# A change to a kernel

A Trainium2 kernel in raw Bass. Each change is traced through the code before it is run; then its result is given, and at the end why.

## The inputs

From the reference program:

~~~python
kernel_name = 'mk_metaformer_d2_conv_nchw128_r2_36a2cf'
~~~

The reference program's inputs, by name, type and shape:

~~~text
x: float32 [4, 64, 128, 128]
L0_conv_s_ll: float32 [64]
L0_conv_s_lh: float32 [64]
L0_conv_s_hl: float32 [64]
L0_conv_s_hh: float32 [64]
L0_conv_w1: float32 [64, 256]
L0_conv_b1: float32 [64]
L0_conv_w2: float32 [256, 64]
L0_conv_b2: float32 [256]
L0_ffn_gate_w: float32 [32, 64]
L0_ffn_gate_b: float32 [32]
L0_ffn_weight1: float32 [32, 65, 256]
L0_ffn_weight2: float32 [32, 257, 64]
L1_conv_w_ud: float32 [64, 64, 9]
L1_conv_w_du: float32 [64, 64, 9]
L1_conv_w_lr: float32 [64, 64, 9]
L1_conv_w_rl: float32 [64, 64, 9]
L1_ffn_router_w: float32 [64, 8]
L1_ffn_router_b: float32 [8]
L1_ffn_expert_w: float32 [8, 64, 64]
L1_ffn_expert_b: float32 [8, 64]
~~~

## The kernel

This version passes the check below. Parts that the changes do not touch are left out, as marked.

~~~python
import numpy as np
import concourse.bass as bass
from concourse import mybir
from contextlib import ExitStack
F32 = mybir.dt.float32
F32R = mybir.dt.float32r
BF16 = mybir.dt.bfloat16
U32 = mybir.dt.uint32
ACT = mybir.ActivationFunctionType
ALU = mybir.AluOpType
AXX = mybir.AxisListType.X
P = 128
B, C, H, W = 4, 64, 128, 128
HP, WP = H // 2, W // 2
JR = 4
N = JR * W
NG = HP // JR
CHUNKS = NG * B
# ... lines 19 to 24 stand in the diff
PAD = 8
SENTINEL = 2.0
EPS_C, EPS_T = 1e-6, 1e-5
def back(k, u, steps, unroll):
    return k + (u - steps) // unroll, (u - steps) % unroll
def valid(k, u, unroll, total):
    return not isinstance(k, int) or 0 <= k * unroll + u < total
def wait(engine, sem, count):
    if not isinstance(count, int) or count > 0:
        engine.wait_ge(sem, count)
def settle(engine, sem):
    engine.sem_inc(sem, 1)
def pipelined(engine, step, total, unroll, lag, tail=0, head=1):
    for t in range(head * unroll):
        step(t // unroll, t % unroll)
    with engine.Fori(head, total // unroll - tail) as k:
        for u in range(unroll):
            step(k, u)
    for t in range(total - tail * unroll, total + lag):
        step(t // unroll, t % unroll)
# ... lines 45 to 48 left out
class Chain:
    def __init__(self, engine, sem, base=0, count=0):
        self.engine, self.sem, self.base, self.count = engine, sem, base, count
    def __call__(self, instruction):
        self.count += 1
        instruction.then_inc(self.sem, 1)
        self.engine.wait_ge(self.sem, self.base + self.count)
def bcast(ap, axis, count):
    out = ap.unsqueeze(axis)
    shape = list(out.shape)
    shape[axis] = count
    return out.to_broadcast(shape)
class Mem:
    def __init__(self, nc, ctx, phase):
        self.nc, self.ctx, self.phase = nc, ctx, phase
    def sb(self, name, shape, dt=F32):
        return self.ctx.enter_context(self.nc.sbuf_tensor(f"{self.phase}_{name}", shape, dt))
    def ps(self, name, shape=(P, 512), dt=F32):
        return self.ctx.enter_context(self.nc.psum_tensor(f"{self.phase}_{name}", list(shape), dt))
    def sem(self, name):
        return self.ctx.enter_context(self.nc.semaphore(f"{self.phase}_{name}"))
    def sems(self, name, n):
        return [self.sem(f"{name}{i}") for i in range(n)]
MIX_LOADS = 2 + 12 + 1 + 2
def load_mixture(sp, g, a):
    def load(dst, src):
        sp.dma_start(dst, src, allow_slow_non_contiguous=True).then_inc(g.mix_loaded, 16)
# ... lines 76 to 81 left out
class Views:
    def __init__(self, tensor, at):
        self.tensor, self.at = tensor, at
    def take(self, *shape, parts=P):
# ... lines 86 to 94 left out
def setup_block0(nc, g, a):
    with ExitStack() as ctx:
        m = Mem(nc, ctx, "su")
        w1n = m.sb("w1n", [C, 4, 2, C])
        w2n = m.sb("w2n", [P, 4, C + 1])
        s4 = m.sb("s4", [P, 4])
        gwn = m.sb("gwn", [E0, 2, C])
# ... lines 102 to 108 stand in the diff
        psB = m.ps("psB")
        loaded, ident_ready, const_ready = m.sem("loaded"), m.sem("ident"), m.sem("const")
        turned, gate_blocks, gate_centred = m.sem("turned"), m.sem("gblk"), m.sem("gcen")
        rec_ready, rec_turned, exp_ready, chain, done = (
            m.sem("rec"), m.sem("recT"), m.sem("es"), m.sem("chain"), m.sem("done"))
        g.setup_sems = [loaded, ident_ready, const_ready, turned, gate_blocks, gate_centred, rec_ready, rec_turned,
                        exp_ready, chain, done]
        NL = 2 * 8 + 1 + 4 + 1
        with nc.Block() as block:
            @block.sync
            def _(sp):
                def load(dst, src):
                    sp.dma_start(dst, src, allow_slow_non_contiguous=True).then_inc(loaded, 16)
                for h in range(2):
                    part = slice(h * C, h * C + C)
                    load(w1n[:, :, h], a["w1"].rearrange("o (j c) -> o j c", j=4))
                    load(gwn[:, h], a["gate_w"])
                    load(w2n[part, :, 0:C], a["w2"].rearrange("(j c) o -> c j o", j=4))
# ... lines 127 to 133 stand in the diff
                sp.wait_ge(loaded, 16 * NL)
            @block.gpsimd
            def _(pool):
                pool.memset(g.ident, 0.0).then_inc(ident_ready, 1)
                pool.wait_ge(ident_ready, 1)
                pool.affine_select(out=g.ident, in_=g.ident, compare_op=ALU.not_equal, fill=1.0,
                                   base=0, pattern=[[-1, P]], channel_multiplier=1).then_inc(ident_ready, 1)
            @block.vector
            def _(dve):
                link = Chain(dve, chain)
                link(dve.memset(g.J[:], 0.0))
                dve.memset(g.J[0:C, 0:C], 1.0 / C)
                dve.memset(g.J[C:P, C:P], 1.0 / C)
# ... lines 147 to 154 stand in the diff
                dve.wait_ge(ident_ready, 2)
                dve.tensor_tensor(g.Cm[:], g.ident, g.J[:], ALU.subtract).then_inc(const_ready, 1)
                dve.wait_ge(loaded, 16 * NL)
                dve.scalar_tensor_tensor(tmp[:, 0], w2n[:, 1], sg[:], w2n[:, 0], ALU.mult, ALU.add)
# ... lines 159 to 165 stand in the diff
                                           psG[h * C:h * C + C, 0:E0])
                last.then_inc(gate_blocks, 1)
                dve.wait_ge(exp_ready, 1)
                link(dve.tensor_scalar(es[:], es[:], 0.5, None, ALU.mult))
                dve.tensor_tensor(es[:, 1:2], es[:, 1:2], sg[:], ALU.mult)
                link(dve.tensor_tensor(es[:, 3:4], es[:, 3:4], sg[:], ALU.mult))
                T = psT[:, 0:4 * C].rearrange("p (j o) -> p j o", j=4)
                dve.tensor_scalar(tmp[:, 0, 0:C], T[:, 0], es[:, 0:1], None, ALU.mult)
                link(dve.tensor_scalar(tmp[:, 1, 0:C], T[:, 2], es[:, 2:3], None, ALU.mult))
                dve.scalar_tensor_tensor(tmp[:, 2, 0:C], T[:, 1], es[:, 1:2], tmp[:, 0, 0:C], ALU.mult, ALU.add)
                link(dve.scalar_tensor_tensor(tmp[:, 3, 0:C], T[:, 3], es[:, 3:4], tmp[:, 1, 0:C],
                                              ALU.mult, ALU.add))
# ... lines 178 to 185 stand in the diff
            def _(act):
                act.wait_ge(loaded, 16 * NL)
                act.activation(es[:], s4[:], ACT.Exp).then_inc(exp_ready, 1)
            @block.tensor
            def _(pe):
                pe.wait_ge(ident_ready, 2)
                pe.wait_ge(loaded, 16 * NL)
                for j in range(4):
                    pe.transpose(psT[:, j * C:j * C + C], w1n[:, j].rearrange("o h c -> o (h c)"), g.ident[0:C, 0:C])
# ... lines 195 to 442 stand in the diff
        v = Views(g.X, 0)
        e2 = [v.take(TOK + PAD), v.take(TOK + PAD)]
        v = Views(g.X, g.small_at)
        gath, xcg = v.take(2, K0, C), v.take(2, K0, C)
        sqg = gath
# ... lines 448 to 455 left out
        mean, var, pooled = v.take(2, K0), v.take(2, K0), v.take(2, C)
# ... lines 457 to 459 left out
        rows = m.sb("rows", [P, 2, K0], U32)
        psw, pso, psp, psh, pst = (m.ps(n) for n in ("psw", "pso", "psp", "psh", "pst"))
        chain, swap_ready, swapped, biased, exped, packed, swapped2, rows_ready, gathered = (
            m.sem(n) for n in ("chain", "swr", "sw", "nb", "exp", "pk", "sw2", "rows", "gath"))
        indexed, vln, vexp, pooled_r, poolT, pT_r, hid_r, hT_r, out_r, oT_r, outT_r, done = (
            m.sem(n) for n in ("mi", "vln", "vexp", "pool", "poolT", "pT", "hid", "hT", "out", "oT", "outT", "dn"))
        pair_of = [g.E[:, 0:TOK], g.E[:, TOK + PAD:2 * TOK + PAD]]
        padded = [g.E[:, 0:TOK + PAD], g.E[:, TOK:2 * TOK + PAD]]
        data_of = [e2[0][:, 0:TOK], e2[1][:, PAD:TOK + PAD]]
        with nc.Block() as block:
            @block.vector
            def _(dve):
                link = Chain(dve, chain)
                link(dve.memset(g.D[:], 0.0))
                for q in range(4):
                    part = slice(q * E0, q * E0 + E0)
                    dve.memset(hpc[part], float(P * (q % 2)))
                    for p in range(2):
# ... lines 478 to 495 left out
                dve.tensor_scalar(nb, nb, g.gate_b[:], None, ALU.add).then_inc(biased, 1)
# ... lines 497 to 508 left out
                dve.tensor_scalar(own[:, :, K0:2 * K0], jf, hpc, None, ALU.add).then_inc(packed, 1)
# ... lines 510 to 535 left out
                dve.tensor_scalar(var, var, 1.0 / C, None, ALU.mult).then_inc(vln, 1)
# ... lines 537 to 544 left out
                for p in range(2):
                    dve.tensor_tensor(pair_of[p], pair_of[p], data_of[p], ALU.subtract).then_inc(done, 1)
# ... lines 547 to 558 left out
                last.then_inc(done, 1)
                dve.wait_ge(done, 3)
            @block.scalar
            def _(act):
                load_ln_exp(nc, act)
                act.wait_ge(biased, 1)
                for p in range(2):
                    act.activation(own[:, p, 0:K0], mx[:, p], ACT.Exp, bias=nb[:, p:p + 1]).then_inc(exped, 1)
# ... lines 567 to 571 left out
                act.activation(var, var, ACT.Ln, bias=g.eps[:, 1:2]).then_inc(vexp, 1)
                act.wait_ge(vexp, 1)
                act.activation(var, var, ACT.Exp, scale=-0.5).then_inc(vexp, 1)
# ... lines 575 to 578 left out
            def _(pool):
                pool.wait_ge(rows_ready, 1)
                for p in range(2):
                    for i in range(K0):
                        pool.indirect_dma_start(
                            out=gath[:, p, i, :], out_offset=None,
                            in_=g.x1tok.rearrange("b j w (h c) -> (b j w h) c", h=2),
                            in_offset=bass.IndirectOffsetOnAxis(ap=rows[:, p, i:i + 1], axis=0),
                        ).then_inc(gathered, 16)
            @block.tensor
            def _(pe):
# ... lines 590 to 602 left out
                for e in range(E0):
                    for t in range(2):
                        at = (t * E0 + e) * B
# ... lines 606 to 622 left out
def apply_and_first_scan(nc, g, a):
# ... lines 624 to 626 left out
    with ExitStack() as ctx:
        m = Mem(nc, ctx, "af")
        sq_hi, sq_lo, Jr = m.sb("sqh", [P, N], F32R), m.sb("sql", [P, N], F32R), g.Jr
        dl, vv = m.ps("dl"), m.ps("vv")
        xc = [m.ps(f"xc{b}") for b in range(B)]
        ps = [m.ps(f"ps{r}") for r in range(2)]
        xin, x2_out = m.sems("xin", B), m.sems("x2o", B)
        s = {n: m.sem(n) for n in ("delta", "x2", "centred", "squared", "var", "lnv", "rstd", "normed")}
        s.update(zip(("hi", "full", "lo", "conv"), g.scan_sems[0][:4]))
        s.update(zip(("high", "parts"), g.setup_sems[0:2]))
# ... lines 637 to 643 left out
        def sq(n):
# ... lines 645 to 652 left out
        with nc.Block() as block:
            @block.sync
            def _(sp):
                def load(k, b, buf):
                    wait(sp, x2_out[b], k * 16)
                    settle(sp, g.settled)
                    wait(sp, s["centred"], k * B + b - B + 1)
                    sp.dma_start(buf[b], g.x1s[bass.ds(k * B + b, 1)].rearrange("t p n -> p (t n)")
                                 ).then_inc(xin[b], 16)
# ... lines 662 to 679 left out
            def _(pe):
# ... lines 681 to 696 left out
                def centre(k, b, buf):
# ... lines 698 to 705 left out
                def variance(n):
                    wait(pe, s["lnv"], n)
                    wait(pe, s["high"], n + 1)
                    pe.matmul(vv[:], Jr[:], sq_hi[:], start=True, stop=False)
                    wait(pe, s["parts"], n + 1)
                    pe.matmul(vv[:], Jr[:], sq_lo[:], start=False, stop=True).then_inc(s["var"], 1)
# ... lines 712 to 743 left out
            def _(pool):
                for n in range(CHUNKS):
                    pool.wait_ge(s["squared"], n + 1)
                    wait(pool, s["var"], n)
                    pool.wait_ge(s["high"], n + 1)
                    pool.tensor_tensor(sq_lo[:], sq(n), sq_hi[:].bitcast(F32), ALU.subtract).then_inc(s["parts"], 1)
            @block.vector
            def _(dve):
# ... lines 752 to 771 left out
                def norm(k, b, n):
                    kk, bb = back(k, b, 1, B)
                    wait(dve, s["rstd"], n + 1)
                    at = bb * HP * WP + kk * (JR * WP)
# ... lines 776 to 791 left out
def scan_weights(nc, g, a, passes, in_x):
    with ExitStack() as ctx:
# ... lines 794 to 797 left out
        ident = v.take(P) if in_x else m.sb("id", [P, P])
        loads = 16 * 2 * len(passes)
        psa, psb = ([m.ps(f"{n}{i}") for i in range(2)] for n in ("a", "b"))
        loaded, idr, turned, copied, chain, done, pads = g.weight_sems
        A8 = 8
        def blocks(t, pi):
            Tv = t.rearrange("p (d po c) -> p d po c", d=ND, po=2)
            rows = slice(pi * C, pi * C + C)
# ... lines 806 to 810 left out
            def _(sp):
                for i in passes:
                    w = ("w_ud", "w_du", "w_lr", "w_rl")[i]
                    for h in range(2):
                        sp.dma_start(wn[i][:, h], a[w].rearrange("o c t -> o (c t)")).then_inc(loaded, 16)
                sp.wait_ge(loaded, loads)
# ... lines 817 to 828 left out
            def _(act):
                for n in range(len(passes)):
                    act.wait_ge(turned, n + 1)
                    wait(act, done, n - 1)
                    act.activation(wf[n % 2][:, 0:A8], psa[n % 2][:].rearrange("p (t c) -> p t c", t=A8), ACT.Copy)
                    act.activation(wf[n % 2][:, A8], psb[n % 2][:, 0:C], ACT.Copy).then_inc(copied, 1)
# ... lines 835 to 860 left out
def scan_pass(nc, g, a, i):
    vertical, reverse, turn = i < 2, i % 2 == 1, i == 1
    with ExitStack() as ctx:
        m = Mem(nc, ctx, f"s{i}")
        ps = [m.ps(f"ps{r}") for r in range(2)]
# ... lines 866 to 878 left out
        with nc.Block() as block:
            if i in (1, 2):
                @block.sync
                def _(sp):
                    for sem in g.scan_sems[1 - i % 2]:
                        sp.sem_clear(sem)
                    if i == 2:
                        load_mixture(sp, g, a)
            @block.tensor
            def _(pe):
                def step(k, r):
# ... lines 890 to 906 left out
            def _(dve):
# ... lines 908 to 912 left out
                def step(n):
# ... lines 914 to 967 left out
def top2_mixture(nc, g, a, y_out):
    G2 = 2 * E1
    BLOCKS = 6
    ROWS = BLOCKS * G2
    TILES = N // P
    TW = P + G2
# ... lines 974 to 976 left out
    PAIRS = CHUNKS // 2
# ... lines 978 to 980 left out
    with ExitStack() as ctx:
# ... lines 982 to 985 left out
        bhi, bias = m.sb("bhi", [ROWS, 2 * C], F32R), m.sb("bias", [ROWS, 2 * C], F32R)
# ... lines 987 to 994 left out
        xh, xl, Cmr = m.sb("xh", [P, N], F32R), m.sb("xl", [P, N], F32R), m.sb("Cmr", [P, P], F32R)
# ... lines 996 to 1016 left out
        def xview(t, i):
            k, u = divmod(t, 2)
            at = (2 * u + i) * HP * WP + k * (JR * WP)
# ... lines 1020 to 1026 left out
        def now(t):
            return 0 <= t < PAIRS
        with nc.Block() as block:
            @block.sync
            def _(sp):
# ... lines 1032 to 1035 left out
                def copy_tokens(t, i):
                    n = 2 * t + i
                    wait(sp, s["xcs"], n + 1)
                    wait(sp, s["z"], (n - 3) * EP)
                    for h in range(2):
                        for half in range(2):
                            sp.dma_start(nd[t % 2][i][half * C:half * C + C, h, :],
                                         nS[t % 2][i][h * C:h * C + C]).then_inc(nd_in[t % 2][i], 16)
# ... lines 1044 to 1069 left out
            def _(pe):
                pe.wait_ge(prep_done, 1)
                def centre(t, i):
                    n = 2 * t + i
                    wait(pe, s["xparts"], n + 1)
                    wait(pe, s["readA"], n)
                    pe.matmul(bankA[:], Cmr[:], xh[:], start=True, stop=False)
                    pe.matmul(bankA[:], Cmr[:], xl[:], start=False, stop=True).then_inc(s["centred"], 1)
                def tiles(t, i):
                    n = 2 * t + i
                    wait(pe, s["xcs"], n + 1)
                    for bank, t0, done, free in order:
# ... lines 1082 to 1084 left out
                        for v in range(2):
                            at = (t0 + v) * P
# ... lines 1087 to 1098 left out
                def broadcast(t, q):
# ... lines 1100 to 1103 left out
                    for h in range(2):
                        at = h * E1 + 2 * ep
# ... lines 1106 to 1140 left out
            def _(act):
# ... lines 1142 to 1154 left out
                def read_tiles(t, i):
# ... lines 1156 to 1159 left out
                    for bank, t0, done, free in order:
                        wait(act, s[done], n + 1)
                        rows = (i * TILES + t0) * 2
                        tv = bank[:, 0:2 * TW].rearrange("p (t x) -> p t x", t=2)
# ... lines 1164 to 1173 left out
                def rstd(t):
                    act.activation(LV[:], V[:], ACT.Ln, bias=g.eps[:, 1:2], scale=1.0 / C).then_inc(s["lnv"], 1)
                    wait(act, s["gates"], t - 1)
                    act.wait_ge(s["lnv"], t + 1)
                    act.activation(R[t % 2][:], LV[:], ACT.Exp, scale=-0.5).then_inc(s["rstd"], 1)
# ... lines 1179 to 1206 left out
            def _(pool):
                def x3(t, i):
                    wait(pool, x2_in[t % 2][i], (t // 2) * 16 + 16)
                    xv = xview(t, i).rearrange("p v (j w) -> p v j w", j=JR)
                    pool.tensor_tensor(xv, natural(x2[t % 2][i][:]), xv, ALU.add).then_inc(s["x3"], 1)
                def low_part(t, i):
                    wait(pool, s["xhigh"], 2 * t + i + 1)
                    pool.tensor_tensor(xl[:].rearrange("p (v n) -> p v n", v=2), xview(t, i),
                                       xh[:].rearrange("p (v n) -> p v n", v=2).bitcast(F32), ALU.subtract
                                       ).then_inc(s["xparts"], 1)
                def scale(t):
                    wait(pool, s["rstd"], t + 1)
                    wait(pool, s["logits"], 4 * t + 4)
                    pool.tensor_tensor(L[:], L0[:], over(R[t % 2][:]), ALU.mult).then_inc(s["logits_used"], 1)
# ... lines 1221 to 1223 left out
                def weigh(t):
# ... lines 1225 to 1228 left out
                    pool.tensor_tensor(F1[:], F1[:], EX[:], ALU.mult).then_inc(s["weighed"], 1)
                def split(t):
# ... lines 1231 to 1242 left out
                    pool.tensor_tensor(gp[u][:, :, 2], gp[u][:, :, 1].bitcast(F32), none, ALU.add).then_inc(s["gates"], 1)
# ... lines 1244 to 1261 left out
            def _(dve):
# ... lines 1263 to 1285 left out
                def z_of(t, q):
                    i, ep = divmod(q, EP)
                    wait(dve, s["bcast"], t * UNITS + q + 1)
# ... lines 1289 to 1291 left out
                    dve.tensor_tensor(Z[q % 4][:], pg[q % 2][:].rearrange("p (h n) -> p h n", h=2), nd[t % 2][i][:],
                                      ALU.mult).then_inc(s["z"], 1)
# ... lines 1294 to 1300 left out
                def choose(t, n):
# ... lines 1302 to 1309 left out
                    elif n == 1:
                        before(1)
                        dve.tensor_tensor(L[:], L[:], over(m1[:]), ALU.subtract).then_inc(s["shifted"], 1)
# ... lines 1313 to 1365 left out
def metaformer_kernel(nc, a, out):
    g = Shared()
    with ExitStack() as ctx:
        m = Mem(nc, ctx, "g")
        g.x1s = nc.dram_tensor("x1s", [CHUNKS, P, N], F32).ap()
        g.x1tok = nc.dram_tensor("x1tok", [B, HP, W, P], F32).ap()
        g.x2s = nc.dram_tensor("x2s", [CHUNKS, P, N], F32).ap()
# ... lines 1373 to 1379 stand in the diff
        g.weight_sems = [m.sem(f"w_{n}") for n in ("ld", "id", "tn", "cp", "ch", "dn", "pads")]
# ... lines 1381 to 1389 stand in the diff
        g.W1, g.W2 = v.take(E0, HID), v.take(E0, 2, C)
        g.ident, g.Alow, g.Brec, g.Gc = v.take(P), v.take(2, C), v.take(2, P), v.take(2 * E0)
        g.w2bias = v.take(C, parts=E0)
        g.small_at = v.at
        with ExitStack() as early:
            me = Mem(nc, early, "g")
            g.E = me.sb("E", [P, 2 * TOK + PAD])
# ... lines 1397 to 1433 left out
~~~

## The check

Each version is built for the chip and then run in the instruction-level simulator with its race detector on. The run must end, and the outputs must be finite and agree with the reference within bounds. A version can fail by a data race, a semaphore race, a deadlock, NaN or inf, wrong values, a read of memory that it has not written, or a refusal by the build. The simulator fills memory that was never written with NaN and refuses most reads of bytes that still belong to an earlier tile.

## Change 1, to the kernel above

~~~diff
--- before.py
+++ after.py
@@ -19,6 +19,7 @@
 SLOT = B * HP * WP
 TOK = HP * W
 E0, HID, K0 = 32, 256, 8
+XBUFS = 10
 E1 = 8
 TAPS = 9
 ND = 5
@@ -102,7 +103,7 @@
         es = m.sb("es", [P, 4])
         sg = m.sb("sg", [P, 1])
         tmp = m.sb("tmp", [P, 4, C + 1])
-        bcomb = m.sb("bcomb", [P, 2, C + 1])
+        bcomb = m.sb("bcomb", [P, 2, 2, C])
         gtb = m.sb("gtb", [P, 2 * E0])
         psT = m.ps("psT")
         psG = m.ps("psG")
@@ -127,7 +128,7 @@
                     load(w2n[part, :, C:C + 1], a["b2"].rearrange("(j c o) -> c j o", j=4, o=1))
                     for j, s in enumerate(("s_ll", "s_lh", "s_hl", "s_hh")):
                         load(s4[part, j:j + 1], a[s].rearrange("(c o) -> c o", o=1))
-                load(g.b1[:], a["b1"].rearrange("(c o) -> c o", o=1))
+                load(g.b1[0:C], a["b1"].rearrange("(c o) -> c o", o=1))
                 for q in range(4):
                     load(g.gate_b[q * E0:q * E0 + E0, :], a["gate_b"].rearrange("(e o) -> e o", o=1))
                 load(g.w2bias, a["weight2"][:, HID:HID + 1, :].rearrange("e h o -> e (h o)"))
@@ -147,8 +148,7 @@
                 dve.memset(g.eps[:, 0:1], EPS_C)
                 dve.memset(g.eps[:, 1:2], EPS_T)
                 dve.memset(gtb[:], 0.0)
-                for low in g.lowS:
-                    dve.memset(low[C:C + 1], 1.0)
+                dve.memset(g.b1[C:P], 0.0)
                 dve.memset(g.E[:, TOK:TOK + PAD], SENTINEL)
                 dve.memset(sg[0:C], 1.0)
                 link(dve.memset(sg[C:P], -1.0))
@@ -159,7 +159,8 @@
                 link(dve.scalar_tensor_tensor(tmp[:, 1], w2n[:, 3], sg[:], w2n[:, 2], ALU.mult, ALU.add))
                 dve.tensor_tensor(tmp[:, 2], tmp[:, 0], tmp[:, 1], ALU.add)
                 link(dve.tensor_tensor(tmp[:, 3], tmp[:, 0], tmp[:, 1], ALU.subtract))
-                dve.tensor_scalar(bcomb[:], tmp[:, 2:4], 0.5, None, ALU.mult).then_inc(rec_ready, 1)
+                dve.tensor_scalar(g.b2c[:], tmp[:, 2:4, C], 0.5, None, ALU.mult)
+                dve.tensor_scalar(bcomb[:], bcast(tmp[:, 2:4, 0:C], 2, 2), 0.5, None, ALU.mult).then_inc(rec_ready, 1)
                 dve.wait_ge(turned, 1)
                 for h in range(2):
                     last = dve.tensor_copy(gtb[h * C:h * C + C, h * E0:h * E0 + E0],
@@ -178,8 +179,7 @@
                 dve.tensor_tensor(g.Alow[:, 0], tmp[:, 2, 0:C], tmp[:, 3, 0:C], ALU.add)
                 link(dve.tensor_tensor(g.Alow[:, 1], tmp[:, 2, 0:C], tmp[:, 3, 0:C], ALU.subtract))
                 dve.wait_ge(rec_turned, 1)
-                link(dve.tensor_copy(g.Brec[0:C + 1],
-                                     psB[0:C + 1, 0:2 * P].rearrange("p (v c) -> p v c", v=2)))
+                link(dve.tensor_copy(g.Brec, psB[:, 0:2 * P].rearrange("p (v c) -> p v c", v=2)))
                 dve.wait_ge(gate_centred, 1)
                 link(dve.tensor_copy(g.Gc, psG[:, 256:256 + 2 * E0]))
             @block.scalar
@@ -195,248 +195,248 @@
                 pe.transpose(psG[:, 0:E0], gwn[:].rearrange("e h c -> e (h c)"), g.ident[0:E0, 0:E0]).then_inc(turned, 1)
                 pe.wait_ge(rec_ready, 1)
                 for v in range(2):
-                    last = pe.transpose(psB[0:C + 1, v * P:v * P + P], bcomb[:, v], g.ident)
+                    last = pe.transpose(psB[:, v * P:v * P + P], bcomb[:, v].rearrange("p r c -> p (r c)"), g.ident)
                 last.then_inc(rec_turned, 1)
                 pe.wait_ge(const_ready, 1)
                 pe.wait_ge(gate_blocks, 1)
                 pe.matmul(psG[:, 256:256 + 2 * E0], g.Cm[:], gtb[:], start=True, stop=True,
                           ).then_inc(gate_centred, 1)
 def wavelet_mixer(nc, g, a):
-    U = 8
-    S_VAR, S_LOW, S_REC, S_TOK, S_TVAR = 1, 2, 3, 4, 5
-    AHEAD = 2
-    LAG = S_TVAR + 1
+    AHEAD = 3
+    LAG = 5
+    PAIRS = CHUNKS // 2
     with ExitStack() as ctx:
         m = Mem(nc, ctx, "wm")
         xc = [m.ps("xc0"), m.ps("xc1")]
-        vl, rec, tc, tt, lg, tv = (m.ps(n) for n in ("vl", "rec", "tc", "tt", "lg", "tv"))
-        xin, x1_out, tok_out = m.sems("xin", U), m.sems("x1o", U), m.sems("tko", 4)
+        va, rec, tc, tt, lg, tv = (m.ps(n) for n in ("va", "rec", "tc", "tt", "lg", "tv"))
+        xin, x1_out, tok_out = m.sems("xin", XBUFS), m.sems("x1o", XBUFS), m.sems("tko", 4)
         s = {n: m.sem(n) for n in (
             "centred", "squared", "var", "lnv", "rstd", "normed", "low", "low_s", "rec", "x1",
-            "high", "parts", "xhigh", "xparts", "x1high", "x1parts", "tcentred", "tsquared", "tturned", "tcopied", "logits", "tvar", "tln", "trstd", "glog")}
-        xh, xl, x1h, x1l, sq_hi, sq_lo = (m.sb(n, [P, N], F32R) for n in ("xh", "xl", "x1h", "x1l", "sqh", "sql"))
-        Jr, Cmr, exact_ready = g.Jr, m.sb("Cmr", [P, P], F32R), m.sem("exact")
+            "high", "parts", "xhigh", "xparts", "tcentred", "tsquared", "tturned", "tcopied", "logits", "tvar",
+            "tln")}
+        s.update(zip(("trstd", "glog"), g.scan_sems[1][4:6]))
+        exact_ready = m.sem("exact")
+        xh, xl = ([m.sb(f"{n}{i}", [P, N], F32R) for i in range(2)] for n in ("xh", "xl"))
+        sq_hi, sq_lo, Jr, Cmr = m.sb("sqh", [P, N], F32R), m.sb("sql", [P, N], F32R), g.Jr, m.sb("Cmr", [P, P], F32R)
         xr, sq, rr, nn, lowS, tsq, ts, trs = g.xr, g.sq, g.rr, g.nn, g.lowS, g.tsq, g.ts, g.trs
         x_src = a["x"].rearrange("b c (j t) w -> b t c j w", t=2)
         tok_dst = g.x1tok.rearrange("b j w x -> b w j x")
+        steps = range(CHUNKS + LAG)
+        def now(c):
+            return 0 <= c < CHUNKS
+        def buf(c):
+            return xr[c % XBUFS]
         with nc.Block() as block:
             @block.sync
             def _(sp):
-                def load(k, u):
-                    wait(sp, x1_out[u], k * 16)
-                    settle(sp, g.settled)
-                    wait(sp, s["logits"], k * U + u - U + 1)
-                    wait(sp, s["tturned"], k * U + u - U + 1)
-                    rows = k * (JR * U // B) + (u // B) * JR
+                def load(c):
+                    wait(sp, x1_out[c % XBUFS], c // XBUFS * 16)
+                    wait(sp, s["tturned"], c - XBUFS + 1)
+                    wait(sp, s["logits"], (c - XBUFS) // 2 * 2 + 2)
                     for t in range(2):
-                        sp.dma_start(xr[u][t * C:t * C + C].rearrange("p (j w) -> p j w", j=JR),
-                                     x_src[u % B, t][:, bass.ds(rows, JR), :]).then_inc(xin[u], 16)
+                        sp.dma_start(buf(c)[t * C:t * C + C].rearrange("p (j w) -> p j w", j=JR),
+                                     x_src[c % B, t][:, c // B * JR:c // B * JR + JR, :]).then_inc(xin[c % XBUFS], 16)
                 def load_experts(q):
-                    e = slice(q * E0 // U, (q + 1) * E0 // U)
+                    e = slice(q * E0 // 8, (q + 1) * E0 // 8)
                     sp.dma_start(g.W1[0:C + 1, e], a["weight1"][e].rearrange("e d h -> d e h")
                                  ).then_inc(g.experts_loaded, 16)
                     for t in range(2):
                         sp.dma_start(g.W2[:, e, t, :], a["weight2"][e, t * P:t * P + P, :].rearrange(
                             "e p o -> p e o")).then_inc(g.experts_loaded, 16)
-                def step(k, u):
-                    kk, uu = back(k, u, -AHEAD, U)
-                    if valid(kk, uu, U, CHUNKS):
-                        load(kk, uu)
-                    if isinstance(k, int) and k == 0:
-                        load_experts(u)
-                    k3, u3 = back(k, u, S_REC, U)
-                    if valid(k3, u3, U, CHUNKS):
-                        wait(sp, s["x1"], k3 * U + u3 + 1)
-                        sp.dma_start(g.x1s[bass.ds(k3 * U + u3, 1)].rearrange("t p n -> p (t n)"),
-                                     xr[u3]).then_inc(x1_out[u3], 16)
-                    k4, u4 = back(k, u, S_TOK, U)
-                    if valid(k4, u4, U, CHUNKS):
-                        wait(sp, s["tcopied"], k4 * U + u4 + 1)
-                        rows = k4 * (JR * U // B) + (u4 // B) * JR
-                        sp.dma_start(tok_dst[u4 % B][:, bass.ds(rows, JR), :],
-                                     ts[u4 % 4].rearrange("p (j x) -> p j x", j=JR)
-                                     ).then_inc(tok_out[u4 % 4], 16)
-                for u in range(AHEAD):
-                    load(0, u)
+                def store_x1(c):
+                    wait(sp, s["x1"], c + 1)
+                    sp.dma_start(g.x1s[c:c + 1].rearrange("t p n -> p (t n)"), buf(c)).then_inc(x1_out[c % XBUFS], 16)
+                def store_tokens(c):
+                    wait(sp, s["tcopied"], c + 1)
+                    sp.dma_start(tok_dst[c % B][:, c // B * JR:c // B * JR + JR, :],
+                                 ts[c % 4].rearrange("p (j x) -> p j x", j=JR)).then_inc(tok_out[c % 4], 16)
+                for c in range(AHEAD):
+                    load(c)
                 for sem in g.setup_sems:
                     sp.sem_clear(sem)
-                pipelined(sp, step, CHUNKS, U, LAG, tail=1)
-                for u in range(U):
-                    sp.wait_ge(x1_out[u], 16 * (CHUNKS // U))
+                for c in steps:
+                    if now(c + AHEAD):
+                        load(c + AHEAD)
+                    if 8 <= c < 16:
+                        load_experts(c - 8)
+                    if now(c - 3):
+                        store_x1(c - 3)
+                    if now(c - 4):
+                        store_tokens(c - 4)
+                for u in range(XBUFS):
+                    sp.wait_ge(x1_out[u], 16 * len(range(u, CHUNKS, XBUFS)))
                 for u in range(4):
                     sp.wait_ge(tok_out[u], 16 * (CHUNKS // 4))
             @block.tensor
             def _(pe):
                 pe.wait_ge(exact_ready, 1)
-                def step(k, u):
-                    c3, u3 = back(k, u, S_REC, U)
-                    if valid(c3, u3, U, CHUNKS):
-                        n = c3 * U + u3
-                        wait(pe, s["low_s"], n + 1)
-                        wait(pe, s["x1"], n)
-                        for v in range(2):
-                            last = pe.matmul(rec[:, v * (N // 2):(v + 1) * (N // 2)], g.Brec[0:C + 1, v],
-                                             lowS[u3 % 2], start=True, stop=True)
-                        last.then_inc(s["rec"], 1)
-                    c5, u5 = back(k, u, S_TVAR, U)
-                    if valid(c5, u5, U, CHUNKS) and u5 % 2 == 1:
-                        pair = c5 * (U // 2) + u5 // 2
-                        wait(pe, s["tsquared"], 2 * pair + 2)
-                        wait(pe, s["tln"], pair)
-                        for half in range(2):
-                            last = pe.matmul(tv[half * C:half * C + C, :], g.J[:, C - E0:C + E0],
-                                             tsq[half], start=True, stop=True)
-                        last.then_inc(s["tvar"], 2)
-                        wait(pe, s["glog"], pair)
-                        for half in range(2):
-                            last = pe.matmul(lg[half * C:half * C + C, :], g.Gc, xr[u5 - 1 + half],
-                                             start=True, stop=True)
-                        last.then_inc(s["logits"], 2)
-                    c4, u4 = back(k, u, S_TOK, U)
-                    if valid(c4, u4, U, CHUNKS):
-                        n = c4 * U + u4
-                        wait(pe, s["x1parts"], n + 1)
-                        wait(pe, s["tsquared"], n)
-                        pe.matmul(tc[:], Cmr[:], x1h[:], start=True, stop=False)
-                        pe.matmul(tc[:], Cmr[:], x1l[:], start=False, stop=True).then_inc(s["tcentred"], 1)
-                        wait(pe, s["tcopied"], n)
-                        for j in range(JR):
-                            last = pe.transpose(tt[:, j * P:j * P + P], xr[u4][:, j * W:j * W + W], g.ident)
-                        last.then_inc(s["tturned"], 1)
-                    c2, u2 = back(k, u, S_LOW, U)
-                    if valid(c2, u2, U, CHUNKS):
-                        n = c2 * U + u2
-                        wait(pe, s["normed"], n + 1)
-                        wait(pe, s["lnv"], n + 1)
-                        nv = nn[u2 % 2].rearrange("p (q v) -> p v q", v=2)
-                        for v in range(2):
-                            last = pe.matmul(vl[0:C, 0:N // 2], g.Alow[:, v], nv[:, v],
-                                             start=(v == 0), stop=(v == 1))
-                        last.then_inc(s["low"], 1)
-                    if valid(k, u, U, CHUNKS):
-                        n = k * U + u
-                        wait(pe, s["xparts"], n + 1)
-                        wait(pe, s["normed"], n - 1)
-                        pe.matmul(xc[u % 2][:], Cmr[:], xh[:], start=True, stop=False)
-                        pe.matmul(xc[u % 2][:], Cmr[:], xl[:], start=False, stop=True
-                                  ).then_inc(s["centred"], 1)
-                    c1, u1 = back(k, u, S_VAR, U)
-                    if valid(c1, u1, U, CHUNKS):
-                        n = c1 * U + u1
-                        wait(pe, s["parts"], n + 1)
-                        wait(pe, s["low_s"], n)
-                        wait(pe, s["lnv"], n)
-                        pe.matmul(vl[:], Jr[:], sq_hi[:], start=True, stop=False)
-                        pe.matmul(vl[:], Jr[:], sq_lo[:], start=False, stop=True
-                                  ).then_inc(s["var"], 1)
-                pipelined(pe, step, CHUNKS, U, LAG)
+                def centre(c):
+                    wait(pe, s["xparts"], c + 1)
+                    wait(pe, s["normed"], c - 1)
+                    pe.matmul(xc[c % 2][:], Cmr[:], xh[c % 2][:], start=True, stop=False)
+                    pe.matmul(xc[c % 2][:], Cmr[:], xl[c % 2][:], start=False, stop=True).then_inc(s["centred"], 1)
+                def variance(c):
+                    wait(pe, s["parts"], c + 1)
+                    wait(pe, s["lnv"], c)
+                    pe.matmul(va[:], Jr[:], sq_hi[:], start=True, stop=False)
+                    pe.matmul(va[:], Jr[:], sq_lo[:], start=False, stop=True).then_inc(s["var"], 1)
+                def low(c):
+                    wait(pe, s["normed"], c + 1)
+                    wait(pe, s["low_s"], c)
+                    wait(pe, s["tln"], (c - 2) // 2)
+                    nv = nn[c % 2].rearrange("p (q v) -> p v q", v=2)
+                    for v in range(2):
+                        last = pe.matmul(tv[v * C:v * C + C, 0:N // 2], g.Alow[:, v], nv[:, v], start=True, stop=True)
+                    last.then_inc(s["low"], 1)
+                def gate_logits(pair):
+                    wait(pe, s["x1"], 2 * pair + 2)
+                    wait(pe, s["glog"], pair)
+                    for half in range(2):
+                        last = pe.matmul(lg[half * C:half * C + C, :], g.Gc, buf(2 * pair + half), start=True, stop=True)
+                    last.then_inc(s["logits"], 2)
+                def token_variance(pair, c):
+                    wait(pe, s["tsquared"], 2 * pair + 2)
+                    wait(pe, s["low_s"], min(c + 1, CHUNKS))
+                    for half in range(2):
+                        last = pe.matmul(tv[half * C:half * C + C, :], g.J[:, C - E0:C + E0], tsq[half],
+                                         start=True, stop=True)
+                    last.then_inc(s["tvar"], 2)
+                def token_centre(c):
+                    wait(pe, s["x1"], c + 1)
+                    wait(pe, s["tsquared"], c)
+                    pe.matmul(tc[:], g.Cm[:], buf(c), start=True, stop=True).then_inc(s["tcentred"], 1)
+                def turn(c):
+                    wait(pe, s["tcopied"], c)
+                    for j in range(JR):
+                        last = pe.transpose(tt[:, j * P:j * P + P], buf(c)[:, j * W:j * W + W], g.ident)
+                    last.then_inc(s["tturned"], 1)
+                def restore(c):
+                    wait(pe, s["low_s"], c + 1)
+                    wait(pe, s["x1"], c)
+                    for v in range(2):
+                        last = pe.matmul(rec[:, v * (N // 2):(v + 1) * (N // 2)], g.Brec[:, v], lowS[c % 2],
+                                         start=True, stop=True)
+                    last.then_inc(s["rec"], 1)
+                for c in steps:
+                    if now(c):
+                        centre(c)
+                    if now(c - 1):
+                        variance(c - 1)
+                    if now(c - 2):
+                        low(c - 2)
+                    if now(c - 4) and c % 2 == 1:
+                        gate_logits((c - 4) // 2)
+                        token_variance((c - 4) // 2, c - 2)
+                    if now(c - 3):
+                        token_centre(c - 3)
+                        turn(c - 3)
+                    if now(c - 2):
+                        restore(c - 2)
             @block.scalar
             def _(act):
                 load_ln_exp(nc, act)
-                def step(k, u):
-                    c5, u5 = back(k, u, S_TVAR, U)
-                    if valid(c5, u5, U, CHUNKS) and u5 % 2 == 1:
-                        pair = c5 * (U // 2) + u5 // 2
-                        wait(act, s["tvar"], 2 * pair + 2)
-                        wait(act, s["glog"], pair)
-                        act.activation(trs, tv[:], ACT.Ln, bias=g.eps[:, 1:2]).then_inc(s["tln"], 1)
-                        act.wait_ge(s["tln"], pair + 1)
-                        act.activation(trs, trs, ACT.Exp, scale=-0.5).then_inc(s["trstd"], 1)
-                    c4, u4 = back(k, u, S_TOK, U)
-                    if valid(c4, u4, U, CHUNKS):
-                        n = c4 * U + u4
-                        wait(act, s["tcentred"], n + 1)
-                        wait(act, s["tvar"], n - 1)
-                        act.activation(tsq[u4 % 2], tc[:], ACT.Square).then_inc(s["tsquared"], 1)
-                    c2, u2 = back(k, u, S_LOW, U)
-                    if valid(c2, u2, U, CHUNKS):
-                        n = c2 * U + u2
-                        wait(act, s["low"], n + 1)
-                        wait(act, s["rec"], n - 1)
-                        act.activation(lowS[u2 % 2][0:C], vl[0:C, 0:N // 2], ACT.Identity,
-                                       bias=g.b1[:]).then_inc(s["low_s"], 1)
-                    if valid(k, u, U, CHUNKS):
-                        n = k * U + u
-                        wait(act, s["centred"], n + 1)
-                        wait(act, s["var"], n - 1)
-                        act.activation(sq[u % 2], xc[u % 2][:], ACT.Square).then_inc(s["squared"], 1)
-                    c1, u1 = back(k, u, S_VAR, U)
-                    if valid(c1, u1, U, CHUNKS):
-                        n = c1 * U + u1
-                        wait(act, s["var"], n + 1)
-                        wait(act, s["normed"], n - 1)
-                        act.activation(rr[u1 % 2], vl[:], ACT.Ln, bias=g.eps[:, 0:1]).then_inc(s["lnv"], 1)
-                        act.wait_ge(s["lnv"], n + 1)
-                        act.activation(rr[u1 % 2], rr[u1 % 2], ACT.Exp, scale=-0.5).then_inc(s["rstd"], 1)
-                pipelined(act, step, CHUNKS, U, LAG)
+                def square(c):
+                    wait(act, s["centred"], c + 1)
+                    wait(act, s["parts"], c - 1)
+                    act.activation(sq[c % 2], xc[c % 2][:], ACT.Square).then_inc(s["squared"], 1)
+                def log_of_variance(c):
+                    wait(act, s["var"], c + 1)
+                    wait(act, s["normed"], c - 1)
+                    act.activation(rr[c % 2], va[:], ACT.Ln, bias=g.eps[:, 0:1]).then_inc(s["lnv"], 1)
+                def rstd(c):
+                    act.wait_ge(s["lnv"], c + 1)
+                    act.activation(rr[c % 2], rr[c % 2], ACT.Exp, scale=-0.5).then_inc(s["rstd"], 1)
+                def copy_low(c):
+                    wait(act, s["low"], c + 1)
+                    wait(act, s["rec"], c - 1)
+                    act.activation(lowS[c % 2], tv[:, 0:N // 2], ACT.Identity, bias=g.b1[:]).then_inc(s["low_s"], 1)
+                def token_rstd(pair):
+                    wait(act, s["tvar"], 2 * pair + 2)
+                    wait(act, s["glog"], pair)
+                    act.activation(trs, tv[:], ACT.Ln, bias=g.eps[:, 1:2]).then_inc(s["tln"], 1)
+                    act.wait_ge(s["tln"], pair + 1)
+                    act.activation(trs, trs, ACT.Exp, scale=-0.5).then_inc(s["trstd"], 1)
+                def token_square(c):
+                    wait(act, s["tcentred"], c + 1)
+                    wait(act, s["tvar"], c - 1)
+                    act.activation(tsq[c % 2], tc[:], ACT.Square).then_inc(s["tsquared"], 1)
+                for c in steps:
+                    if now(c):
+                        square(c)
+                    if now(c - 1):
+                        log_of_variance(c - 1)
+                    if now(c - 2):
+                        copy_low(c - 2)
+                    if now(c - 1):
+                        rstd(c - 1)
+                    if now(c - 4) and c % 2 == 1:
+                        token_rstd((c - 4) // 2)
+                    if now(c - 3):
+                        token_square(c - 3)
             @block.gpsimd
             def _(pool):
-                def low_part(c, u, source, high, low, ready, done):
-                    wait(pool, s[ready], c * U + u + 1)
-                    pool.tensor_tensor(low[:], source, high[:].bitcast(F32), ALU.subtract).then_inc(s[done], 1)
-                def step(k, u):
-                    c3, u3 = back(k, u, S_REC, U)
-                    if valid(c3, u3, U, CHUNKS):
-                        low_part(c3, u3, xr[u3], x1h, x1l, "x1high", "x1parts")
-                    kk, uu = back(k, u, -1, U)
-                    if valid(kk, uu, U, CHUNKS):
-                        low_part(kk, uu, xr[uu], xh, xl, "xhigh", "xparts")
-                    if valid(k, u, U, CHUNKS):
-                        low_part(k, u, sq[u % 2], sq_hi, sq_lo, "high", "parts")
-                low_part(0, 0, xr[0], xh, xl, "xhigh", "xparts")
-                pipelined(pool, step, CHUNKS, U, LAG, tail=1)
+                def low_of_square(c):
+                    wait(pool, s["high"], c + 1)
+                    pool.tensor_tensor(sq_lo[:], sq[c % 2], sq_hi[:].bitcast(F32), ALU.subtract).then_inc(s["parts"], 1)
+                def low_of_x(c):
+                    wait(pool, s["xhigh"], c + 1)
+                    wait(pool, s["centred"], c - 1)
+                    pool.tensor_tensor(xl[c % 2][:], buf(c), xh[c % 2][:].bitcast(F32), ALU.subtract
+                                       ).then_inc(s["xparts"], 1)
+                for c in range(2):
+                    low_of_x(c)
+                for c in steps:
+                    if now(c):
+                        low_of_square(c)
+                    if now(c + 2):
+                        low_of_x(c + 2)
             @block.vector
             def _(dve):
                 dve.tensor_copy(Cmr[:], g.Cm[:]).then_inc(exact_ready, 1)
-                def high_of_x(k, u):
-                    wait(dve, xin[u], k * 32 + 32)
-                    wait(dve, s["centred"], k * U + u)
-                    dve.tensor_copy(xh[:], xr[u]).then_inc(s["xhigh"], 1)
-                def step(k, u):
-                    c2, u2 = back(k, u, S_LOW, U)
-                    if valid(c2, u2, U, CHUNKS):
-                        n = c2 * U + u2
-                        wait(dve, s["rstd"], n + 1)
-                        wait(dve, s["low"], n - 1)
-                        dve.tensor_tensor(nn[u2 % 2], xc[u2 % 2][:], rr[u2 % 2], ALU.mult
-                                          ).then_inc(s["normed"], 1)
-                    c3, u3 = back(k, u, S_REC, U)
-                    if valid(c3, u3, U, CHUNKS):
-                        n = c3 * U + u3
-                        wait(dve, s["rec"], n + 1)
-                        xv = xr[u3].rearrange("p (q v) -> p v q", v=2)
-                        dve.tensor_tensor(xv, rec[:].rearrange("p (v q) -> p v q", v=2), xv, ALU.add
-                                          ).then_inc(s["x1"], 1)
-                    c5, u5 = back(k, u, S_TVAR, U)
-                    if valid(c5, u5, U, CHUNKS) and u5 % 2 == 1:
-                        pair = c5 * (U // 2) + u5 // 2
-                        p = (u5 % B) // 2
-                        wait(dve, s["trstd"], pair + 1)
-                        wait(dve, s["logits"], 2 * pair + 2)
-                        at = p * (TOK + PAD) + (c5 * (U // B) + u5 // B) * N
-                        dve.tensor_tensor(g.E[:, bass.ds(at, N)], lg[:], trs, ALU.mult
-                                          ).then_inc(s["glog"], 1)
-                    c4, u4 = back(k, u, S_TOK, U)
-                    if valid(c4, u4, U, CHUNKS):
-                        n = c4 * U + u4
-                        wait(dve, s["tturned"], n + 1)
-                        wait(dve, tok_out[u4 % 4], (c4 * 2 + u4 // 4) * 16)
-                        dve.tensor_copy(ts[u4 % 4], tt[:]).then_inc(s["tcopied"], 1)
-                    if valid(c3, u3, U, CHUNKS):
-                        n = c3 * U + u3
-                        wait(dve, s["tcentred"], n)
-                        wait(dve, s["x1"], n + 1)
-                        dve.tensor_copy(x1h[:], xr[u3]).then_inc(s["x1high"], 1)
-                    kk, uu = back(k, u, -1, U)
-                    if valid(kk, uu, U, CHUNKS):
-                        high_of_x(kk, uu)
-                    if valid(k, u, U, CHUNKS):
-                        n = k * U + u
-                        wait(dve, s["squared"], n + 1)
-                        wait(dve, s["var"], n)
-                        dve.tensor_copy(sq_hi[:], sq[u % 2]).then_inc(s["high"], 1)
-                high_of_x(0, 0)
-                pipelined(dve, step, CHUNKS, U, LAG, tail=1)
+                def high_of_x(c):
+                    wait(dve, xin[c % XBUFS], c // XBUFS * 32 + 32)
+                    wait(dve, s["centred"], c - 1)
+                    dve.tensor_copy(xh[c % 2][:], buf(c)).then_inc(s["xhigh"], 1)
+                def add_restored(c):
+                    wait(dve, s["rec"], c + 1)
+                    xv = buf(c).rearrange("p (q v) -> p v q", v=2)
+                    for v in range(2):
+                        last = dve.scalar_tensor_tensor(xv[:, v], rec[:, v * (N // 2):(v + 1) * (N // 2)],
+                                                        g.b2c[:, v:v + 1], xv[:, v], ALU.add, ALU.add)
+                    last.then_inc(s["x1"], 1)
+                def high_of_square(c):
+                    wait(dve, s["squared"], c + 1)
+                    wait(dve, s["var"], c)
+                    dve.tensor_copy(sq_hi[:], sq[c % 2]).then_inc(s["high"], 1)
+                def normalise(c):
+                    wait(dve, s["rstd"], c + 1)
+                    wait(dve, s["low"], c - 1)
+                    dve.tensor_tensor(nn[c % 2], xc[c % 2][:], rr[c % 2], ALU.mult).then_inc(s["normed"], 1)
+                def copy_tokens(c):
+                    wait(dve, s["tturned"], c + 1)
+                    wait(dve, tok_out[c % 4], c // 4 * 16)
+                    dve.tensor_copy(ts[c % 4], tt[:]).then_inc(s["tcopied"], 1)
+                def scale_logits(pair):
+                    k, p = divmod(pair, B // 2)
+                    wait(dve, s["trstd"], pair + 1)
+                    wait(dve, s["logits"], 2 * pair + 2)
+                    at = p * (TOK + PAD) + k * N
+                    dve.tensor_tensor(g.E[:, at:at + N], lg[:], trs, ALU.mult).then_inc(s["glog"], 1)
+                for c in range(2):
+                    high_of_x(c)
+                for c in range(CHUNKS + LAG + 1):
+                    if now(c - 3):
+                        add_restored(c - 3)
+                    if now(c):
+                        high_of_square(c)
+                    if now(c + 2):
+                        high_of_x(c + 2)
+                    if now(c - 5) and c % 2 == 0:
+                        scale_logits((c - 5) // 2)
+                    if now(c - 1):
+                        normalise(c - 1)
+                    if now(c - 3):
+                        copy_tokens(c - 3)
 def expert_choice(nc, g, a):
     with ExitStack() as ctx:
         m = Mem(nc, ctx, "ec")
@@ -1373,7 +1373,7 @@
         g.Cm, g.Jr = m.sb("Cm", [P, P]), m.sb("J", [P, P], F32R)
         g.J = g.Jr[:].bitcast(F32)
         g.eps = m.sb("eps", [P, 2])
-        g.b1, g.gate_b = m.sb("b1", [C, 1]), m.sb("gate_b", [P, 1])
+        g.b1, g.b2c, g.gate_b = m.sb("b1", [P, 1]), m.sb("b2c", [P, 2]), m.sb("gate_b", [P, 1])
         g.experts_loaded, g.settled = m.sem("experts_loaded"), m.sem("settled")
         g.wexp, g.bn = m.sb("wexp", [P, E1 // 2, C]), m.sb("bn", [12 * E1, C])
         g.rbias, g.rt, g.mix_loaded = m.sb("rbias", [P, E1]), m.sb("rt", [P, 2 * E1]), m.sem("mix_loaded")
@@ -1381,9 +1381,9 @@
         g.scan_sems = [[m.sem(f"{n}{r}") for n in ("hi", "full", "lo", "conv", "turned", "staged")] for r in range(2)]
         g.X = m.sb("X", [P, 2 * SLOT])
         v = Views(g.X, 0)
-        g.xr = [v.take(N) for _ in range(8)]
+        g.xr = [v.take(N) for _ in range(XBUFS)]
         g.sq, g.rr, g.nn, g.tsq = ([v.take(N) for _ in range(2)] for _ in range(4))
-        g.lowS = [v.take(N // 2, parts=C + 1) for _ in range(2)]
+        g.lowS = [v.take(N // 2) for _ in range(2)]
         g.ts = [v.take(N) for _ in range(4)]
         g.trs = v.take(N)
         v = Views(g.X, 2 * (TOK + PAD))
~~~

### Trace

1. The hunks in order.
- `XBUFS = 10`.
- Setup: `bcomb` becomes [P,2,2,C]; `b1` is loaded into rows 0:C and zeroed in C:P; the `lowS` ones row goes; `b2c` is written; `Brec` becomes 128 rows; `psB` takes full transposes.
- `wavelet_mixer`: fully unrolled with ten x buffers. `xh`/`xl` are doubled and `x1h`/`x1l` dropped. `vl` becomes `va`, and `tv` is shared by the low band and the token variance. `trstd`/`glog` are taken from `g.scan_sems[1][4:6]`.
- Globals: `b1` [P,1], new `b2c` [P,2], ten `xr`, 128-row `lowS`.

2. Setup values. `bcast(tmp[:, 2:4, 0:C], 2, 2)` has shape [P,2,2,64], matching `bcomb`. Each transpose is 128x128 into `psB[:, v*128:+128]`, inside one 512-column bank. Rows 0:64 and 64:128 of `Brec` are equal, so `Brec` applied to two partial low bands equals `Brec` applied to their sum. `b1` is added once, since rows C:P are zero. `b2c` is 0.5 times column C, the old bias row. The load count NL is unchanged. `b2c` is written in the setup block, before the mixer reads it. Closed.

3. Space in X. The views take 10·512 + 8·512 + 2·256 + 4·512 + 512 = 12288 floats; W1 starts at 2·8200 = 16400, so nothing overlaps. In the mixer there were six [P,512] tiles and there are six again. `X` and `E` hold 131072 + 65568 = 196640 bytes, and the mixer adds 12288 + 512, giving 209440. Printed globals Cm, J, wexp and bn add 512 + 512 + 1024 + 256 = 2304, giving 211744 of about 212,800. The small globals eps, b1, gate_b, rbias and rt add 112, and growth is the 8 bytes of `b2c` before any padding. Other globals are left out, so the full total cannot be formed. Setup grows by 504 bytes, in a phase thousands of bytes smaller than the mixer.

4. PSUM banks. xc0, xc1, va, rec, tc, tt, lg and tv make eight. Can `tv` be overwritten while ACT reads it? Step 5: `low(3)`, then `token_variance(0, 3)` waits `low_s` >= 4, so `copy_low(3)` has finished. Step 6: `low(4)` waits `tln` >= (4-2)//2 = 1, so the Ln read of pair 0 is done. Step 7: `low(5)` waits `low_s` >= 5, then pair 1 waits 6. Last: pair 31 at step 67 waits min(66,64) = 64. The low band writes partitions 0:64 and 64:128 separately, each with `start=True`. Closed by the `tln`, `low_s` and `glog` waits.

5. Input ring. `load(10)` reuses slot 0: it waits `x1_out[0]` >= 16, `tturned` >= 1 and `logits` >= 2. `load(11)` waits `logits` >= 2, also pair 0. `load(63)` waits `tturned` >= 54 and `logits` >= 54, covering chunk 53. `token_centre` reads the same buffer, but `turn` follows it on PE, and the Trainium skill (TensorE) says matmuls complete in program order. `xin` reaches c//10·32+32 after both halves. Final counts are 7·16 for slots 0-3 and 6·16 for the others, as `len(range(u, CHUNKS, XBUFS))` gives.

6. Split buffers. `high_of_x(c)` waits `centred` >= c-1, so matmul c-2 has consumed slot c%2, and that matmul had waited for Pool's `xparts`. `high_of_square(c)` waits `var` >= c, which frees `sq_hi` and, through `high`, `sq_lo`. `square(c)` waits `parts` >= c-1, and Pool's count implies DVE's read. `normalise(c)` waits `low` >= c-1; `log_of_variance(c)` waits `normed` >= c-1. `token_square(4)` waits `tvar` >= 3, met by pair 1. Closed.

7. Could the new order deadlock? Step 7: PE `centre(7)` needs Pool's `low_of_x(7)` from step 5 and `normed` >= 6 from DVE step 6. `token_variance(1,5)` needs `tsquared` 4 (steps 5 and 6) and `copy_low(5)`, which needs only `low(5)`, issued earlier. ACT `token_rstd(1)` needs `glog` 1, from DVE step 6, whose needs were met at step 5. DVE `add_restored(4)` needs `restore(4)` from PE step 6. SP's `load(10)` needs chunk 0 only. At the tail, DVE runs to index 69, so pair 31 at index 68 is scaled. No cycle.

8. DVE's `scalar_tensor_tensor` takes one PSUM tensor, one SBUF tensor and a [P,1] scalar, all fp32; legal. Both halves are written before `last` increments `x1` on one strict-FIFO engine. `add_restored` overwrites x only after `rec`, which follows `centred` and so Pool's read.

9. Expert loads move to steps 8..15 with the same 8·48 increments. `settle` is removed from this load; the printed `settle` is an increment, and no printed line waits on `g.settled`.

10. The borrowed semaphores. `scan_sems[1][4:6]` are named `turned` and `staged`. ACT increments the first 32 times and DVE the second 32 times, one per pair. Who returns them to 0? The mixer clears `g.setup_sems` only. The first-scan phase uses `g.scan_sems[0][:4]`. In `scan_pass`, `for sem in g.scan_sems[1 - i % 2]` clears set 0 at i = 1 and set 1 at i = 2. Clearing the opposite set means that pass 1 works on set 1, and `turn = i == 1` marks it as the pass that turns its data, the natural user of `turned`. Before the change set 1 was apparently untouched on entering pass 1. Now those two hold 32 and 32, and no printed line clears them before i = 2.

11. Consequence. The waits of pass 1 are left out (lines 866-878, 890-912, 914-967), so the use is inferred from the names and the clearing scheme. Counted from zero, a wait for 1 on `turned` would be met by stale increments, and a consumer could touch the bank or staging buffer while its producer is still writing. A phase boundary does not help, because it orders work without resetting a value. The left-out lines of the phases between might hold a clear, but the earlier version had no visible need for one.

12. Weighing. The mixer closes on every traced access; its riskiest is the shared `tv`, closed by `wait(pe, s["tln"], (c - 2) // 2)` together with the `low_s` and `glog` waits. The one open fault is the stale 32 carried into pass 1. It would most likely appear as unordered accesses to one bank or buffer, with a semaphore report or wrong values as less likely forms. Because the decisive waits are unseen, the forecast of a data race is moderate.

Verdict before the run: it fails with a data race (chance of passing: 44 in 100).

### Result

The version failed with a data race.

~~~text
RaceCondition: Single-core race (core 0)
WRITE(g_yb1) without proper synchronization with prior op READ(g_yb1) which is Activation instruction #659, but this WRITE is only synchronized with Activation instructions through #656.
Prior Instruction I-11876 : ACT Activation out=[dt.float32@g_X_set+2101184:[[32768, 64], [4096, 4], [1, 64]]] in=[dt.float32@g_yb1_set:[[256, 64], [1, 256]], 0, 1, 0] func=ActivationFunctionType.Copy 
Current Instruction I-10992 : DVE TensorScalarPtr wait:S[g_turned1]>=1 out=[dt.float32@g_yb1_set:[[256, 128], [1, 256]]] in=[dt.float32@s1_ps0_set:[[512, 128], [1, 256]], 0, dt.float32@g_X_set+20352:[[32768, 128], [4096, 4], [1, 64]]] op0=AluOpType.max reverse0=False op1=AluOpType.add reverse1=False apply_transpose=False is_tensor_scalar_addr=False is_scalar_tensor_tensor=True is_tensor_tensor_scan=False negate_second_output=False  update:S[g_full1]++1
~~~

## Trying a fix

Steps 10 and 11 found it: DVE's `S[g_turned1]>=1` is met by the 32 left by `trstd`, so its write of `g_yb1` knows ACT only through #656, not #659. Of the borrowed counts `turned` needs zeroing, and `staged` is zeroed with it; the first-scan phase lies between users and likely leaves them idle.

~~~diff
--- before.py
+++ after.py
@@ -654,4 +654,6 @@
             @block.sync
             def _(sp):
+                for sem in g.scan_sems[1][4:6]:
+                    sp.sem_clear(sem)
                 def load(k, b, buf):
                     wait(sp, x2_out[b], k * 16)
~~~

SP returns `turned` and `staged` of set 1 to 0 after the mixer's block and before pass 1, so a wait for 1 needs a new increment. No semaphore or space is added. The clear follows the pattern used for `g.setup_sems`. The remaining risks are a left-out use of the two semaphores in that phase and a second fault in later passes; both look small, since later code is otherwise unchanged. Chance of passing: 88 in 100.

The patched version passed the check.

The run confirms that zeroing both borrowed counts before pass 1 removes the race, and that the first-scan phase, whose idle use of them was a guess at left-out lines, tolerates the clears; the patched version was not run on a chip. It cures the fault: the waits count fresh increments again. It gives up no overlap between compute engines and no part of the change. The clear of `staged` was never tested alone.

## Why change 1 failed

A semaphore keeps its value until something changes it, so a later phase that counts from zero needs it back at 0 after the last borrowed increment. That follows from the code. The Trainium skill's architecture page adds that engines synchronise only through semaphores, and that unsynced access to the same memory is a real hazard. A chip would be harmed too: the buffer could be overwritten before it is copied. Not run on a chip.

Before the change `trstd` and `glog` were the mixer's own semaphores.

The trace in hindsight. The forecast was right. Step 10 decided it, by the final counts on each borrowed semaphore and the absence of a printed clear before `i == 2`. Step 11 rested on left-out waits and on the names. The roles are the other way round from its "a consumer could touch the bank or staging buffer while its producer is still writing": here DVE writes the buffer while ACT may still be reading it.

Step 7 has two false clauses. One says that `copy_low(5)` "needs only `low(5)`", but it also waits `rec` >= 4, which `restore(3)` meets at PE step 5. The other is "SP's `load(10)` needs chunk 0 only". It waits `logits` >= 2, and `gate_logits(0)` waits `x1` >= 2, so chunks 0 and 1 are both needed. Both can be met without waiting on `load(10)`, so no cycle follows from either clause.

The patched version settles, for the simulator, the doubts on build space, the shared `tv` and the input ring. `staged` of set 1 was equally stale; the message does not name it, and the patched version clears it too.

To carry over. When a phase borrows semaphores from a later phase's set, compare their final counts with the value the later phase counts from, and find the clear that lies after the last borrowed increment and wait and before the later phase's first increment or wait on them.
